# A change to a kernel

A Trainium2 kernel in raw Bass. Each change is traced through the code before it is run; then its result is given, and at the end why.

## The inputs

From the reference program:

~~~python
kernel_name = 'mk_adj_preln_d4_adj_r2_7f5823'
~~~

The reference program's inputs, by name, type and shape:

~~~text
x: float32 [4096, 128]
adj: float32 [4096, 4096]
L0_gnn_weight: float32 [128, 128]
L0_gnn_bias: float32 [128]
L1_gnn_beta: float32 [1]
L2_gnn_W: float32 [128, 128]
L2_gnn_b: float32 [128]
L3_gnn_kernels: float32 [2, 128, 64]
L3_gnn_att_kernels: float32 [2, 128]
~~~

## The kernel

This version passes the check below. Parts that the changes do not touch are left out, as marked.

~~~python
from contextlib import ExitStack
import concourse.bass as bass
from concourse import mybir
P = 128
F = 128
N = 4096
T = N // P
HEADS = 2
FH = F // HEADS
NB = 512
J = N // NB
GRID = P // HEADS
CHUNK = 4
# ... lines 14 to 20 stand in the diff
TINY = 1e-18
F32_MIN = -3.4028234663852886e38
F32_MAX = 3.4028234663852886e38
ALU = mybir.AluOpType
# ... lines 25 to 30 stand in the diff
U8 = mybir.dt.uint8
AX_X = mybir.AxisListType.X
RMAX = bass.bass_isa.ReduceOp.max
RADD = bass.bass_isa.ReduceOp.add
class Tally:
    def __init__(self, sem):
        self.sem, self.n = sem, 0
    def up(self, ins):
        ins.then_inc(self.sem, 1)
        self.n = self.n + 1
        return ins
    def wait(self, eng):
        eng.wait_ge(self.sem, self.n)
class looped:
    def __init__(self, eng, count, *tallies):
        self.eng, self.count, self.tallies = eng, count, tallies
    def __enter__(self):
        self.cm = self.eng.Fori(0, self.count)
        i = self.cm.__enter__()
        self.base = [t.n for t, _ in self.tallies]
        for (t, per), b in zip(self.tallies, self.base):
            t.n = i * per + b
        return i
    def __exit__(self, *exc):
        r = self.cm.__exit__(*exc)
        for (t, per), b in zip(self.tallies, self.base):
            t.n = b + self.count * per
        return r
def build(nc, x, adj_t, w0, b0, beta, w2t, b2, k3, att, out):
    with ExitStack() as ctx:
        def sb(name, shape, dt):
            return ctx.enter_context(nc.sbuf_tensor(name, shape, dt))
        sems = {}
        def sem(name):
            if name not in sems:
# ... lines 66 to 83 stand in the diff
        ring0 = view(41088, 8192, F32).rearrange("p (b c) -> p b c", c=NB)
        STAGES, TQ, NQ = 4, 4, 256
        stage = view(49408, 16384, F32).rearrange("p (s t n) -> p s t n", s=STAGES, n=NQ)
        key_diag = view(41088, 8192, BF16).rearrange("p (t k) -> p t k", k=P)
        slots = view(65792, 512, F32).rearrange("p (b k) -> p b k", b=2)
        keys = view(25728, 4096, F32).rearrange("p (i k) -> p i k", k=KEEP)
        tmp = [view(b, 4096, I32) for b in (0, 4096)]
        tri = view(8192, 512, F32)
        flag = view(8704, 128, F32)
        cnt = view(8832, 128, F32)
        seen = view(8960, 128, F32)
# ... lines 95 to 107 stand in the diff
        tp = view(32768, 16384, F32).rearrange("p (t f) -> p t f", f=F)
        dt_ = view(32768, 16384, F32)
        hp = view(32768, 16640, F32).rearrange("p (t c) -> p t c", c=130)
        gs2 = view(32768, 24704, BF16).rearrange("p (t c) -> p t c", c=SPLIT_W)
# ... lines 112 to 118 stand in the diff
        steps = view(23296, 256, F32).rearrange("p (i h) -> p i h", h=HEADS)
        parts = view(23552, 512, F32)
        rest = view(24064, 512, F32)
# ... lines 122 to 124 left out
        RING = 5
        work3 = [view(b, 4096, F32).rearrange("p (h n) -> p h n", h=HEADS)
                 for b in (16384, 20480, 24576, 28672, 69888)]
# ... lines 128 to 136 stand in the diff
        stats = small[:, 0:192].rearrange("p (i c) -> p i c", c=6)
        mv = small[:, 192:256].rearrange("p (i c) -> p i c", c=2)
        rstd = small[:, 256:288]
        degs = small[:, 288:320]
        degp = small[:, 320:352]
        none = small[:, 352:384]
        normp = small[:, 384:416]
        neg_eps_inv = rstd
        misc = small[:, 416:512]
        eps_col = misc[:, 0:1]
        beta_col = misc[:, 1:2]
        nbeta = misc[:, 2:3]
        rowmax = misc[:, 3:4]
        rinv = misc[:, 4:8]
        zero_col = misc[:, 8:9]
        rowmax2 = misc[:, 27:28]
        trange = misc[:, 9:17]
        tstep = misc[:, 17:19]
        tmin = misc[:, 19:21]
        rinv2 = misc[:, 21:25]
# ... lines 157 to 167 stand in the diff
        zmax = rest[:, 0:HEADS * T].rearrange("p (h i) -> p h i", h=HEADS)
        theta = b2s[:].rearrange("p (h k) -> p h k", h=HEADS)
        cp = view(32768, 16640, F32).rearrange("p (t h c) -> p t h c", h=HEADS, c=FH + 1)
        ps = ctx.enter_context(nc.psum_tensor("ps", [P, 8, NB], F32))
# ... lines 172 to 174 left out
        def spread(a, t, k=1):
# ... lines 176 to 178 left out
            return v[:, bass.ds(t, k), :].rearrange("f o p -> f (o p)")
        def spread4(a, g):
            return a.rearrange("f (p t) -> f t p", t=T)[:, bass.ds(g * 4, 4), :]
        def sums1(b, s):
# ... lines 183 to 189 stand in the diff
            eng.sem_inc(sem("waits_passed"), 1)
        def tile(a, i):
            return a[:, bass.ds(i, 1), :].rearrange("p o f -> p (o f)")
        def col(a, i):
            return a[:, bass.ds(i, 1)]
        def blk(a, j, w=NB):
            return a[:, bass.ds(j * w, w)]
# ... lines 197 to 205 stand in the diff
                for q in range(QT):
                    sp.wait_ge(sem("cast"), b * QT + q + 1)
                    sp.dma_start(stage[:, q % STAGES], adj_spread[:, q * TQ:(q + 1) * TQ, bass.ds(b * NQ, NQ)]
                                 ).then_inc(sem(f"adj_in{q % STAGES}"), 16)
            sp.wait_ge(sem("agg0_used"), 2 + T)
            with nc.allow_non_contiguous_dma(reason="one word per node, once"):
                sp.dma_start(deg_dram.rearrange("(i q) -> q i", q=P), degs).then_inc(sem("deg_out"), 16)
            sp.wait_ge(sem("deg_out"), 16)
            sp.dma_start(degp, deg_dram.rearrange("(p t) -> p t", p=P)).then_inc(sem("deg_in"), 16)
            for u in range(2):
                sp.wait_ge(sem(f"v_stored{u}"), 16 * (T // 2))
# ... lines 217 to 226 stand in the diff
            sp.wait_ge(sem("rowt"), 1)
            sp.dma_start(rows_dram.rearrange("r a h (i q) -> (a h i) r q", q=P), rowt).then_inc(sem("rows_out"), 16)
            sp.wait_ge(sem("rows_out"), 16)
            sp.wait_ge(sem("ones"), 4)
            for h in range(HEADS):
                sp.dma_start(moving[32 * h:32 * h + 3, :], rows_dram[:, 0, h, :]).then_inc(sem("rank_in"), 16)
                sp.dma_start(fixed[32 * h + 3:32 * h + 6, :], rows_dram[:, 1, h, :]).then_inc(sem("rank_in"), 16)
            sp.wait_ge(sem("x3"), 1)
            sp.dma_start(out_rows, xr).then_inc(sem("out_stored"), 16)
            sp.wait_ge(sem("out_stored"), 16)
        def moments(dve, c, src, tiles):
            c.wait(dve)
            for i in tiles:
                c.up(nc.vector.bn_stats(tile(stats, i), tile(src, i)))
        def dve_front(dve, c, tag, src, ring):
# ... lines 242 to 249 left out
            with dve.Fori(0, J // 2) as g2:
                for u in range(2):
                    dve.wait_ge(sem("yt" + tag), g2 * 2 + u + 1)
                    for k in range(4):
                        i = g2 * 8 + u * 4 + k
                        ins = nc.vector.tensor_scalar(ring[:, u, k * F:(k + 1) * F], tile(src, i),
                                                      tile(mv, i)[:, 0:1], col(rstd, i), ALU.subtract, ALU.mult)
                    ins.then_inc(sem("y" + tag), 1)
        def pe_front(pe, tag, ring):
            pe.sem_inc(sem("yt" + tag), 2)
# ... lines 260 to 266 left out
        def act_front(act, tag, dst):
            act.sem_inc(sem("ht" + tag), 2)
            act.wait_ge(sem("var" + tag), 1)
            nc.scalar.activation(rstd, mv[:, :, 1], ACT.Sqrt, bias=eps_col).then_inc(sem("std" + tag), 1)
            with act.Fori(0, J // 2) as g2:
                for u in range(2):
                    act.wait_ge(sem("yt" + tag), g2 * 2 + u + 3)
                    nc.scalar.activation(blk(dst, g2 * 2 + u), ps[:, u, :], ACT.Relu).then_inc(sem("ht" + tag), 1)
        def pe_features(pe, tag, h, w):
            pe.wait_ge(sem("ht" + tag), 2 + J)
            for g2 in range(J // 2):
                for u in range(2):
                    pe.wait_ge(sem("g_read" + tag), g2 * 2 + u + 1)
                    for k in range(4):
                        ins = nc.tensor.matmul(ps[:, 2 + u, k * F:(k + 1) * F], spread(h, g2 * 8 + u * 4 + k), w,
                                               start=True, stop=True)
                    ins.then_inc(sem("g" + tag), 1)
        def act_features(act, tag, ring, dst, scale):
            act.wait_ge(sem("y" + tag), J)
            act.sem_inc(sem("g_read" + tag), 2)
# ... lines 287 to 301 left out
        def dve_features(dve, c, tag, ring, dst):
            dve.sem_inc(sem("part3" + tag), 2)
            dve.wait_ge(sem("y" + tag), J)
            c.up(nc.vector.memset(dst[:, :, 3 * F], 1.0))
            with looped(dve, J // 2, (c, 4)) as g2:
                for u in range(2):
                    r = ring[:, u].rearrange("p (k f) -> p k f", f=F)
                    d = [dst[:, bass.ds(g2 * 8 + u * 4, 4), s * F:(s + 1) * F] for s in range(3)]
                    dve.wait_ge(sem("part1" + tag), g2 * 2 + u + 1)
                    c.up(nc.vector.tensor_tensor(r, r, d[0], ALU.subtract))
# ... lines 312 to 314 left out
                    nc.vector.tensor_tensor(d[2], r, d[1], ALU.subtract).then_inc(sem("part3" + tag), 1)
            c.wait(dve)
            dve.wait_ge(sem("part3" + tag), 2 + J)
            nc.vector.memset(zero_col, 0.0).then_inc(sem("split" + tag), 1)
        def pe_aggregate(pe, i, u, tag, src, width, credit_wait):
            pe.wait_ge(sem("agg" + tag + "_used"), credit_wait)
            for t in range(T):
                ins = nc.tensor.matmul(ps[:, u, 0:width], adj8[:, t, i * P:(i + 1) * P], src[:, t, 0:width],
# ... lines 323 to 325 left out
        def _(pool):
            nc.gpsimd.memset(ident[:], 0.0).then_inc(sem("id0"), 1)
            nc.gpsimd.iota(grid[:], [[1, GRID]], base=0, channel_multiplier=0,
                           allow_small_or_imprecise_dtypes=True).then_inc(sem("id0"), 1)
            pool.wait_ge(sem("id0"), 2)
            nc.gpsimd.affine_select(out=ident[:], in_=ident[:], compare_op=ALU.not_equal, fill=1.0, base=0,
                                    pattern=[[-1, P]], channel_multiplier=1).then_inc(sem("ident"), 1)
            nc.gpsimd.iota(key_col, [[0, 1]], base=P, channel_multiplier=1,
                           allow_small_or_imprecise_dtypes=True).then_inc(sem("key_col"), 1)
            with pool.Fori(0, T // 2) as b:
                for u in range(2):
                    pool.wait_ge(sem("v"), b * 2 + u + 1)
                    pool.dma_start(table[bass.ds((b * 2 + u) * P, P), :], vring[:, u, :]
                                   ).then_inc(sem(f"v_stored{u}"), 16)
            pool.wait_ge(sem("agg0"), T)
# ... lines 341 to 380 stand in the diff
                for t in range(T):
                    pool.wait_ge(sem("pv1"), j * T + t + 1)
                    nc.gpsimd.tensor_scalar(work[:, t % 4, :], inv_bc[:, j * NB:(j + 1) * NB], neg_eps_inv[:, t:t + 1], 1.0,
                                            ALU.mult, ALU.add).then_inc(sem("den1"), 1)
# ... lines 385 to 391 left out
            nc.gpsimd.partition_all_reduce(trange[:, 4:8], trange[:, 0:4], P, RMAX).then_inc(sem("trange_all"), 1)
        @block.scalar
        def _(act):
            act.sem_inc(sem("cast"), STAGES)
# ... lines 396 to 401 left out
            act_front(act, "0", ht0)
            act_features(act, "0", ring0, gs, None)
            casts0(QT // 2, QT)
            with act.Fori(1, QB) as b:
                for q in range(QT):
                    act.wait_ge(sem(f"adj_in{q % STAGES}"), b * (16 * (QT // STAGES)) + 16 * (q // STAGES) + 16)
                    nc.scalar.activation(adj_u8[:, q * TQ:(q + 1) * TQ, bass.ds(b * NQ, NQ)], stage[:, q % STAGES],
                                         ACT.Copy, scale=ONE8).then_inc(sem("cast"), 1)
            act.sem_inc(sem("vt"), 2)
            with act.Fori(0, J // 2) as g2:
                for u in range(2):
                    act.wait_ge(sem("vt_ps"), g2 * 2 + u + 1)
# ... lines 414 to 420 stand in the diff
                    act.wait_ge(sem("mask"), r * 2 + 2)
                    nc.scalar.activation(column[:], adj_u8[:, :, bass.ds(n, 1)].rearrange("p t o -> p (t o)"),
                                         ACT.Copy, scale=1.0 / ONE8).then_inc(sem("column"), 1)
            act_front(act, "1", ht)
            act.sem_inc(sem("hp"), 2)
            with act.Fori(0, J // 2) as g2:
                for u in range(2):
                    act.wait_ge(sem("hp_ps"), g2 * 2 + u + 1)
                    nc.scalar.activation(hp[:, bass.ds(g2 * 8 + u * 4, 4), 0:F],
# ... lines 430 to 433 left out
            act.sem_inc(sem("inv_bc"), 2)
            with act.Fori(0, J // 2) as g2:
# ... lines 436 to 441 left out
            with act.Fori(0, J) as j:
                with act.Fori(0, T // 4) as tt:
# ... lines 444 to 454 left out
            act.sem_inc(sem("cp"), 2)
            with act.Fori(0, T // 4) as g2:
                for u in range(2):
                    t0 = g2 * 4 + u * 2
                    act.wait_ge(sem("cp_ps"), g2 * 2 + u + 1)
                    src = ps[:, 2 + u, 0:2 * (F + 2)].rearrange("p (k f) -> p k f", f=F + 2)
# ... lines 461 to 494 left out
        @block.tensor
        def _(pe):
# ... lines 497 to 503 stand in the diff
                    if i % (NQ // P) == 0:
                        pe.wait_ge(sem("cast"), i // (NQ // P) * QT + STAGES + QT)
# ... lines 506 to 513 left out
            for i in range(T):
                for k in range(CHUNKS):
                    if i * CHUNKS + k >= 4:
                        pe.wait_ge(sem("ranked"), i * CHUNKS + k - 3)
# ... lines 518 to 520 left out
                                               key_diag[:, tt, :], start=True, stop=True)
                    ins.then_inc(sem("key_ps"), 1)
# ... lines 523 to 530 stand in the diff
                for u in range(2):
                    pe.wait_ge(sem("vt"), g2 * 2 + u + 1)
                    for k in range(4):
# ... lines 534 to 543 stand in the diff
                    for half in range(2):
                        pe.wait_ge(sem("mask_used"), r * 2 + half + 1)
                        for t in range(T // 2):
                            tt = half * (T // 2) + t
                            ins = nc.tensor.matmul(ps[:, 4 * half + t // 4, (t % 4) * P:(t % 4 + 1) * P],
                                                   column[:, tt:tt + 1].to_broadcast([P, P]), ident_bf[:],
                                                   start=True, stop=True)
                        ins.then_inc(sem("mask"), 1)
            pe.wait_ge(sem("pooled"), 1)
            for g2 in range(J // 2):
                for u in range(2):
                    pe.wait_ge(sem("x0"), g2 * 2 + u + 1)
                    for k in range(4):
                        ins = nc.tensor.transpose(ps[:, u, k * P:(k + 1) * P], blk(dt_, g2 * 8 + u * 4 + k, P), ident[:])
# ... lines 558 to 560 left out
            for g2 in range(J // 2):
                for u in range(2):
                    pe.wait_ge(sem("hp"), g2 * 2 + u + 1)
                    for k in range(4):
                        ins = nc.tensor.transpose(ps[:, 2 + u, k * F:(k + 1) * F], spread(ht, g2 * 8 + u * 4 + k), ident[:])
                    ins.then_inc(sem("hp_ps"), 1)
            pe.wait_ge(sem("inv"), 1)
            for g in range(J):
                pe.wait_ge(sem("inv_bc"), g + 1)
                for k in range(4):
                    ins = nc.tensor.matmul(ps[:, g % 2, k * P:(k + 1) * P],
                                           normp[:, g * 4 + k:g * 4 + k + 1].to_broadcast([P, P]), ident[:],
# ... lines 573 to 576 left out
            pe.sem_inc(sem("pv1"), 4)
# ... lines 578 to 623 left out
            for g in range(J):
# ... lines 625 to 631 left out
                ins.then_inc(sem("cnt"), 1)
# ... lines 633 to 672 left out
        def _(dve):
            c = Tally(sem("dve_chain"))
            c.up(nc.vector.memset(zero_col, 0.0))
            dve.wait_ge(sem("ident"), 1)
            c.up(nc.vector.tensor_copy(ident_bf[:], ident[:]))
# ... lines 678 to 683 left out
            for t in range(T):
                ins = nc.vector.tensor_scalar(key_diag[:, t, :], ident[:], key_col, float(2 ** t), ALU.mult, ALU.mult)
            ins.then_inc(sem("key_diag"), 1)
            dve.wait_ge(sem("w_in"), 16 * 6)
            dve.sem_inc(sem("agg0_used"), 2)
            m = Tally(sem("match_chain"))
            def add0(i, u, stored, step):
                v = vring[:, u, :]
                if step == 0:
                    dve.wait_ge(sem("agg0"), i + 1)
                    if stored is not None:
                        dve.wait_ge(sem(f"v_stored{u}"), stored)
                    c.up(nc.vector.tensor_reduce(v, ps[:, u, 0:3 * F].rearrange("p (s f) -> p f s", s=3), AX_X, ALU.add))
# ... lines 697 to 703 stand in the diff
            def keep(i, u, k):
                if k == 0:
                    wait_reg(dve, sem("ranked"), i * CHUNKS + CHUNKS)
                if k == 2 * (KEEP // 8) - 1:
# ... lines 708 to 717 left out
            def rank0(i, u, stored, first=False):
                for k in range(CHUNKS):
                    wait_reg(dve, sem("key_ps"), i * CHUNKS + k + 1)
                    nc.vector.max(slots[:, u, k * 8:(k + 1) * 8], ps[:, 4 + k % 4, :]).then_inc(sem("ranked"), 1)
# ... lines 722 to 727 left out
            with looped(dve, T // 2 - 1, (c, 4), (m, 4 * (KEEP // 8))) as b:
                rank0(b * 2 + 2, 0, b * 16 + 16)
                rank0(b * 2 + 3, 1, b * 16 + 16)
            for k in range(2 * (KEEP // 8)):
# ... lines 732 to 734 left out
            c.up(nc.vector.tensor_scalar(none, degs, 0.0, F32_MIN, ALU.is_equal, ALU.mult))
            allk = keys.rearrange("p i k -> p (i k)")
            f0 = tmp[0].bitcast(F32)
            c.wait(dve)
            c.up(nc.vector.tensor_scalar(f0, allk, 0.0, None, ALU.is_gt))
            c.wait(dve)
# ... lines 741 to 842 stand in the diff
                    dve.wait_ge(sem("pooled_ps"), g2 * 2 + u + 1)
                    four = pooled[:, bass.ds(g2 * 8 + u * 4, 4), :].rearrange("p k f -> p (k f)")
                    nc.vector.tensor_tensor(four, four, ps[:, u, :], ALU.max).then_inc(sem("x0"), 1)
                    dve.wait_ge(sem("x0"), g2 * 2 + u + 3)
                    for k in range(4):
                        i = g2 * 8 + u * 4 + k
                        ins = nc.vector.scalar_tensor_tensor(tile(xr, i), tile(pooled, i), col(none, i),
                                                             tile(xr, i), ALU.add, ALU.add)
# ... lines 851 to 856 left out
            for t in range(T):
                c.wait(dve)
                c.up(nc.vector.tensor_tensor_reduce(work[:, 3, 0:F], hp[:, t, 0:F], hp[:, t, 0:F], 1.0, 0.0,
                                                    ALU.mult, ALU.add, normp[:, t:t + 1]))
            c.wait(dve)
            nc.vector.memset(zero_col, 0.0).then_inc(sem("sumsq"), 1)
            c.up(nc.vector.tensor_scalar(nbeta, beta_col, -1.0, None, ALU.mult))
# ... lines 864 to 870 left out
            nc.vector.tensor_scalar(neg_eps_inv, normp, -COS_EPS, None, ALU.mult).then_inc(sem("neg_eps_inv"), 1)
            nc.vector.memset(zero_col, 0.0).then_inc(sem("inv"), 1)
            with dve.Fori(0, J // 2) as g2:
                for u in range(2):
                    dve.wait_ge(sem("inv_bc"), g2 * 2 + u + 3)
                    four = spread4(ht, g2 * 2 + u)
                    nc.vector.tensor_tensor(four, four, spread4(inv_bc, g2 * 2 + u), ALU.mult).then_inc(sem("unit"), 1)
            dve.sem_inc(sem("cos1"), 4)
            dve.sem_inc(sem("x1b"), 2)
            def four_tiles(j, tt):
                def cosines(u):
# ... lines 882 to 885 left out
                    nc.vector.tensor_tensor(w, w, ps[:, u, :], ALU.mult).then_inc(sem("cos1"), 1)
                def masked(u):
                    w = work[:, u, :]
                    dve.wait_ge(sem("exp1"), j * T + tt * 4 + u + 1)
                    nc.vector.tensor_tensor(w, w, adj_u8[:, bass.ds(tt * 4 + u, 1), bass.ds(j * NB, NB)].rearrange(
                        "p o n -> p (o n)"), ALU.mult).then_inc(sem("prob1"), 1)
# ... lines 892 to 930 left out
            nc.vector.memset(zero_col, 0.0).then_inc(sem("deg1"), 1)
# ... lines 932 to 936 left out
            nc.vector.memset(zero_col, 0.0).then_inc(sem("deg_inv"), 1)
# ... lines 938 to 949 left out
            nc.vector.memset(zero_col, 0.0).then_inc(sem("att"), 1)
            dve.sem_inc(sem("agg2_used"), 2)
# ... lines 952 to 974 left out
            nc.vector.tensor_scalar(trange[:, 2:4], trange[:, 2:4], -1.0, None, ALU.mult).then_inc(sem("trange"), 1)
# ... lines 976 to 992 left out
            nc.vector.memset(zero_col, 0.0).then_inc(sem("ind"), 1)
            for g in range(J):
                dve.wait_ge(sem("cnt"), g + 1)
# ... lines 996 to 998 left out
                nc.vector.tensor_reduce(steps[:, 4 * g:4 * g + 4, :], reach.rearrange("p (i h k) -> p i h k", i=4, h=HEADS),
                                        AX_X, ALU.add).then_inc(sem("reach"), 1)
# ... lines 1001 to 1027 left out
            def masked3(g):
# ... lines 1029 to 1031 left out
                nc.vector.scalar_tensor_tensor(w, w, F32_MAX, adj8[:, t:t + 1, j * NB:(j + 1) * NB].to_broadcast(
                    [P, HEADS, NB]), ALU.min, ALU.mult).then_inc(sem("prob3"), 1)
# ... lines 1034 to 1056 left out
            nc.vector.memset(zero_col, 0.0).then_inc(sem("x3"), 1)
# ... lines 1058 to 1081 left out
~~~

## The check

Each version is built for the chip and then run in the instruction-level simulator with its race detector on. The run must end, and the outputs must be finite and agree with the reference within bounds. A version can fail by a data race, a semaphore race, a deadlock, NaN or inf, wrong values, a read of memory that it has not written, or a refusal by the build. The simulator fills memory that was never written with NaN and refuses most reads of bytes that still belong to an earlier tile.

## Change 1, to the kernel above

~~~diff
--- before.py
+++ after.py
@@ -14,7 +14,12 @@
 CHUNKS = T // CHUNK
 KEEP = 32
 KEY0 = 134 * P
-GATHERS = 4
+HEAD = 8
+GROUPS = ((0, HEAD, T), (T - HEAD, 0, HEAD))
+CLASSES = KEEP // 2 + 2
+ROW = KEEP // 2 + 1
+SLOTS = 8
+BODY = 16
 ROOM = 60.0
 LN_EPS = 1e-5
 COS_EPS = 1e-7
@@ -25,6 +30,7 @@
 ACT = mybir.ActivationFunctionType
 F32 = mybir.dt.float32
 BF16 = mybir.dt.bfloat16
+I16 = mybir.dt.int16
 FP8 = mybir.dt.float8e4
 I32 = mybir.dt.int32
 U32 = mybir.dt.uint32
@@ -66,18 +72,20 @@
                 sems[name] = ctx.enter_context(nc.semaphore(name))
             return sems[name]
         rows_dram = nc.dram_tensor("score_rows", (3, 2, HEADS, N), BF16).ap()
-        list_dram = nc.dram_tensor("dense_rows", (2 * N, 1), I32).ap()
+        list_dram = nc.dram_tensor("sorted_lists", (N, ROW), I32).ap()
+        pool_dram = nc.dram_tensor("pooled_rows", (N, F), F32).ap()
         table = nc.dram_tensor("v_table", (N + 1, F), F32).ap()
         deg_dram = nc.dram_tensor("deg_rows", (N,), F32).ap()
         adj8 = sb("adj8", [P, T, N], FP8)
         ONE8 = 56.0
         adj_u8 = adj8[:].bitcast(U8)
-        arena = sb("arena", [P, 73984 // 4], F32)
+        arena = sb("arena", [P, 74000 // 4], F32)
         def view(at, nbytes, dt):
             v = arena[:, at // 4:(at + nbytes) // 4]
             return v if dt == F32 else v.bitcast(dt)
         SPLIT_W = 3 * F + 2
         CP_W = HEADS * (FH + 1)
+        HB = 4 * NB
         x0 = view(0, 16384, F32).rearrange("p (i f) -> p i f", f=F)
         ht0 = view(24704, 16384, F32)
         gs = view(0, 24704, BF16).rearrange("p (t c) -> p t c", c=SPLIT_W)
@@ -95,13 +103,26 @@
         pos = view(9088, 128, I32)
         posf = view(9216, 128, F32)
         ids = view(9344, 128, I32)
-        scan = view(9472, 512, F32).rearrange("p (b w i) -> p b w i", b=2, w=2)
-        tile_max = view(9984, 256, F32).rearrange("p (w i) -> p w i", w=2)
+        turns = view(9472, 128, I32)
+        order = view(9600, 128, F32)
+        ends = view(9728, 128, F32)
+        top = view(9856, 128, F32)
+        word_id = view(9984, 128, F32)
+        last = view(10112, 4, F32)
+        lists_out = view(10240, T * ROW * 4, I32).rearrange("p (i w) -> p i w", w=ROW)
+        turn_of = view(12416, 2048, F32)
+        passed = view(14464, 1024, BF16)
+        CELLS = CLASSES * T
+        spot = [CLASSES * g0 for g0, _, _ in GROUPS] + [CELLS]
+        member = view(16384, CELLS * 4, F32)
+        place = view(18688, CELLS * 4, F32)
         LIST_END = 16
         rows_list = view(0, 16384, I32)[0:1, :]
         pooled = view(16384, 16384, F32).rearrange("p (i f) -> p i f", f=F)
-        index = view(65792, 4096, I32).rearrange("p (i k) -> p i k", k=KEEP)
-        gathered = view(69888, 2048, F32).rearrange("p (s f) -> p s f", f=F)
+        index = view(65792, 4096, I32)
+        flat = view(65792, 4112, I32)
+        gathered = view(69904, SLOTS * 512, F32).rearrange("p (s f) -> p s f", f=F)
+        sorted_rows = view(69904, T * ROW * 4, I32).rearrange("p (i w) -> p i w", w=ROW)
         vring = view(24704, 1024, F32).rearrange("p (b f) -> p b f", b=2)
         xr = view(0, 16384, F32).rearrange("p (i f) -> p i f", f=F)
         ht = view(16384, 16384, F32)
@@ -112,7 +133,8 @@
         vt = view(49408, 16384, F32)
         inv_bc = view(49408, 16384, F32)
         work = view(65792, 8192, F32).rearrange("p (b c) -> p b c", c=NB)
-        junk = view(71936, 2048, U8)
+        w0s = view(66432, 512, F32)
+        b0s = view(66944, 512, F32)
         ind = view(16384, 4096, FP8).rearrange("p (t k) -> p t k", k=P)
         reach = view(20480, 2048, F32)
         rowt = view(22528, 768, BF16).rearrange("p (r q) -> p r q", r=3)
@@ -128,9 +150,7 @@
         flip = view(65792, 4096, F32).rearrange("p (h n) -> p h n", h=HEADS)
         ident = sb("ident", [P, P], F32)
         ident_bf = sb("ident_bf", [P, P], BF16)
-        w0s = sb("w0s", [P, F], F32)
         w2s = sb("w2s", [P, F], F32)
-        b0s = sb("b0s", [P, F], F32)
         b2s = sb("b2s", [P, F], F32)
         k3s = sb("k3s", [P, F + 2], F32)
         small = sb("small", [P, 512], F32)
@@ -157,11 +177,16 @@
         s_col = misc[:, 25:27]
         tneigh = sb("tneigh", [P, T * HEADS], F32)[:].rearrange("p (t h) -> p t h", h=HEADS)
         control = sb("control", [P, 4, T], I32)
-        index_now = sb("index_now", [P, GATHERS], I32)[:]
+        row_ids = control[:, 2, :]
+        turn_tile = sb("turn_tile", [P, N // SLOTS], I32)[0:1, :]
+        index_now = sb("index_now", [P, BODY], I32)[:]
+        rows_flip = small[0:T, 0:P].bitcast(I32)
+        ones_col = misc[:, 30:31]
         best = view(66304, 128, F32)
         key_col = misc[:, 28:29]
         minus_one = misc[:, 29:30]
         column = view(49152, 64, BF16)
+        ones_bf = view(49216, 64, BF16)[:, 0:1]
         grid = sb("grid", [P, GRID], F32)
         part_self = parts[:, 0:HEADS * T].rearrange("p (h i) -> p h i", h=HEADS)
         part_neigh = parts[:, HEADS * T:2 * HEADS * T].rearrange("p (h t) -> p h t", h=HEADS)
@@ -183,7 +208,6 @@
             return ps[:, 4 + 2 * b + s // 2, s % 2 * (NB // 2):(s % 2 + 1) * (NB // 2)]
         QB = N // NQ
         QT = T // TQ
-        HB = 4 * NB
         block = ctx.enter_context(nc.Block())
         def wait_reg(eng, s, value):
             eng.wait_ge(s, value)
@@ -197,9 +221,9 @@
         @block.sync
         def _(sp):
             sp.dma_start(x0, x_rows).then_inc(sem("x0_in"), 16)
-            for dst, src in ((w0s[:], w0), (w2s[:], w2t),
+            for dst, src in ((w0s, w0), (w2s[:], w2t),
                              (k3s[:, 0:F].rearrange("p (h f) -> p h f", h=HEADS), k3.rearrange("h d f -> d h f")),
-                             (b0s[:], b0.partition_broadcast(P)), (b2s[:], b2.partition_broadcast(P)),
+                             (b0s, b0.partition_broadcast(P)), (b2s[:], b2.partition_broadcast(P)),
                              (beta_col, beta.partition_broadcast(P))):
                 sp.dma_start(dst, src).then_inc(sem("w_in"), 16)
             with sp.Fori(0, QB) as b:
@@ -217,10 +241,19 @@
             sp.wait_ge(sem("key_ps"), CHUNKS * T)
             sp.dma_start(tp, table[0:N].rearrange("(p t) f -> p t f", p=P)).then_inc(sem("tp_in"), 16)
             sp.wait_ge(sem("row_put"), 16 * T)
-            sp.dma_start(rows_list, list_dram[0:N].rearrange("n o -> o n")).then_inc(sem("rows_in"), 16)
+            sp.dma_start(sorted_rows.rearrange("p i w -> p (i w)"),
+                         list_dram.rearrange("(q i) w -> q (i w)", q=P)).then_inc(sem("sorted_in"), 16)
+            sp.wait_ge(sem("rows_flip"), 1)
+            sp.wait_ge(sem("control"), 1)
+            far = sp.value_load(control[0:1, 1, 2:3], min_val=0, max_val=N - HEAD * P)
+            sp.dma_start(rows_list[:, 0:N - HEAD * P], rows_flip[0:T - HEAD, :]).then_inc(sem("far_in"), 16)
+            sp.wait_ge(sem("far_in"), 16)
+            sp.dma_start(rows_list[:, bass.ds(far, HEAD * P)], rows_flip[T - HEAD:T, :]).then_inc(sem("rows_in"), 16)
             sp.dma_start(xr[LIST_END:P], x_rows[LIST_END:P]).then_inc(sem("xr_in"), 16)
             sp.wait_ge(sem("pooled"), 1)
             sp.dma_start(xr[0:LIST_END], x_rows[0:LIST_END]).then_inc(sem("xr_in"), 16)
+            sp.wait_ge(sem("pool_put"), 16 * T)
+            sp.dma_start(pooled, pool_dram.rearrange("(i q) f -> q i f", q=P)).then_inc(sem("pooled_in"), 16)
             sp.wait_ge(sem("x1b"), 2 + J)
             sp.dma_start(work[:, 2, 0:HEADS * F], att.rearrange("h f -> (h f)").partition_broadcast(P)
                          ).then_inc(sem("att_in"), 16)
@@ -341,40 +374,41 @@
             nc.gpsimd.memset(tri, 0.0).then_inc(sem("tri0"), 1)
             pool.wait_ge(sem("tri0"), 1)
             pool.dma_start(table[N:N + 1, :], tri[0:1, :]).then_inc(sem("zero_row"), 16)
-            pool.dma_start(list_dram[0:N].rearrange("(p t) o -> p (t o)", p=P), tri[:, 0:T].bitcast(I32)
-                           ).then_inc(sem("zero_row"), 16)
-            pool.wait_ge(sem("zero_row"), 32)
-            nc.gpsimd.affine_select(out=tri, in_=tri, compare_op=ALU.is_ge, fill=1.0, base=0,
-                                    pattern=[[-1, P]], channel_multiplier=1).then_inc(sem("tri"), 1)
+            pool.wait_ge(sem("zero_row"), 16)
+            nc.gpsimd.affine_select(out=tri, in_=tri, compare_op=ALU.is_gt, fill=-1.0, base=0,
+                                    pattern=[[1, P]], channel_multiplier=-1).then_inc(sem("tri"), 1)
             nc.gpsimd.iota(ids, [[P, T]], base=0, channel_multiplier=1).then_inc(sem("ids"), 1)
-            pool.wait_ge(sem("flag"), 1)
-            nc.gpsimd.partition_all_reduce(tile_max[:, 0, :], seen, P, RMAX).then_inc(sem("tile_max"), 1)
-            nc.gpsimd.partition_all_reduce(tile_max[:, 1, :], flag, P, RADD).then_inc(sem("tile_max"), 1)
-            pool.wait_ge(sem("ids"), 1)
+            nc.gpsimd.iota(turn_of, [[1, N // SLOTS]], base=0, channel_multiplier=0,
+                           allow_small_or_imprecise_dtypes=True).then_inc(sem("turn_of"), 1)
+            pool.wait_ge(sem("lists"), 1)
             pool.wait_ge(sem("pos"), 1)
             for i in range(T):
                 pool.indirect_dma_start(list_dram, bass.IndirectOffsetOnAxis(pos[:, i:i + 1].bitcast(U32), 0),
-                                        ids[:, i:i + 1], None).then_inc(sem("row_put"), 16)
+                                        lists_out[:, i, :], None).then_inc(sem("row_put"), 16)
+            pool.wait_ge(sem("turns"), 1)
+            nc.gpsimd.partition_all_reduce(top, seen, P, RMAX).then_inc(sem("top"), 1)
             for u in range(2):
                 pool.wait_ge(sem(f"v_stored{u}"), 16 * (T // 2))
-            pool.wait_ge(sem("index"), 1)
+            pool.wait_ge(sem("flat"), 1)
             pool.wait_ge(sem("control"), 1)
-            with pool.Fori(0, T) as i:
-                turns = pool.value_load(control[0:1, 0, bass.ds(i, 1)], min_val=1, max_val=KEEP // GATHERS)
-                before = pool.value_load(control[0:1, 1, bass.ds(i, 1)], min_val=0, max_val=T * KEEP // GATHERS)
-                with pool.Fori(0, turns) as k:
-                    turn = before + k
-                    for half in range(2):
-                        h = GATHERS // 2
-                        pool.wait_ge(sem("used"), turn * GATHERS + half * h + h)
-                        nc.gpsimd.tensor_copy(index_now[:, half * h:(half + 1) * h],
-                                              index[:, bass.ds(i, 1), bass.ds(k * GATHERS + half * h, h)].rearrange(
-                                                  "p o k -> p (o k)")).then_inc(sem("index_now"), 1)
-                        wait_reg(pool, sem("index_now"), turn * 2 + half + 1)
-                        for s in range(half * h, (half + 1) * h):
-                            pool.indirect_dma_start(gathered[:, s, :], None, table,
-                                                    bass.IndirectOffsetOnAxis(index_now[:, s:s + 1].bitcast(U32), 0)
-                                                    ).then_inc(sem(f"gathered{s}"), 16)
+            rounds = pool.value_load(control[0:1, 1, 0:1], min_val=1, max_val=T * KEEP // BODY)
+            nc.gpsimd.tensor_copy(index_now[:, 0:4], flat[:, 0:4]).then_inc(sem("index_now"), 1)
+            with pool.Fori(0, rounds) as r:
+                for k in range(BODY // 4):
+                    nxt = (k + 1) % 4
+                    nc.gpsimd.tensor_copy(index_now[:, nxt * 4:nxt * 4 + 4], flat[:, bass.ds(r * BODY + (k + 1) * 4, 4)]
+                                          ).then_inc(sem("index_now"), 1)
+                    wait_reg(pool, sem("index_now"), r * 4 + k + 1)
+                    for s in range(k * 4, k * 4 + 4):
+                        wait_reg(pool, sem("used"), r * BODY + s + 1)
+                        pool.indirect_dma_start(gathered[:, s % SLOTS, :], None, table,
+                                                bass.IndirectOffsetOnAxis(index_now[:, s:s + 1].bitcast(U32), 0)
+                                                ).then_inc(sem(f"gathered{s % SLOTS}"), 16)
+            wait_reg(pool, sem("index_now"), rounds * (BODY // 4) + 1)
+            wait_reg(pool, sem("used"), rounds * BODY + SLOTS)
+            for i in range(T):
+                pool.indirect_dma_start(pool_dram, bass.IndirectOffsetOnAxis(row_ids[:, i:i + 1].bitcast(U32), 0),
+                                        pooled[:, i, :], None).then_inc(sem("pool_put"), 16)
             pool.wait_ge(sem("inv_bc"), 2 + J)
             pool.wait_ge(sem("neg_eps_inv"), 1)
             for j in range(J):
@@ -414,7 +448,7 @@
                     nc.scalar.activation(blk(vt, g2 * 2 + u), ps[:, u, :], ACT.Copy).then_inc(sem("vt"), 1)
             act.wait_ge(sem("rows_in"), 16)
             act.wait_ge(sem("control"), 1)
-            count = act.value_load(control[0:1, 2, T - 1:T], min_val=0, max_val=N)
+            count = act.value_load(control[0:1, 1, 1:2], min_val=0, max_val=N)
             with act.If(count > 0):
                 with act.Fori(0, count) as r:
                     n = act.value_load(rows_list[:, bass.ds(r, 1)], min_val=0, max_val=N - 1)
@@ -497,7 +531,7 @@
             pe.wait_ge(sem("ident"), 1)
             pe_front(pe, "0", ring0)
             pe.wait_ge(sem("w_in"), 16 * 6)
-            pe_features(pe, "0", ht0, w0s[:])
+            pe_features(pe, "0", ht0, w0s)
             pe.wait_ge(sem("split0"), 1)
             def aggregate0(i, t0, t1):
                 if t0 == 0:
@@ -523,8 +557,14 @@
                     if i + 1 < T:
                         aggregate0(i + 1, k * CHUNK, (k + 1) * CHUNK)
             pe.wait_ge(sem("tri"), 1)
-            pe.wait_ge(sem("flag"), 1)
-            nc.tensor.matmul(ps[:, 2, 0:T], tri, flag, start=True, stop=True).then_inc(sem("rank"), 1)
+            pe.wait_ge(sem("member"), 1)
+            pe.wait_ge(sem("ranked"), CHUNKS * T)
+            for g in range(2):
+                cells = member[:, spot[g]:spot[g + 1]]
+                nc.tensor.matmul(ps[:, 4 + g, 0:spot[g + 1] - spot[g]], ones_col.to_broadcast([P, P]), cells,
+                                 start=True, stop=True).then_inc(sem("totals"), 1)
+                nc.tensor.matmul(ps[:, 2 + g, 0:spot[g + 1] - spot[g]], tri, cells, start=True, stop=True
+                                 ).then_inc(sem("above"), 1)
             pe.wait_ge(sem("tp_in"), 16)
             pe.wait_ge(sem("agg0_used"), 2 + T)
             for g2 in range(J // 2):
@@ -534,10 +574,13 @@
                         ins = nc.tensor.transpose(ps[:, u, k * P:(k + 1) * P], tile(tp, g2 * 8 + u * 4 + k), ident[:])
                     ins.then_inc(sem("vt_ps"), 1)
             pe.wait_ge(sem("vt"), 2 + J)
+            pe.wait_ge(sem("word_id"), 1)
+            nc.tensor.transpose(ps[0:T, 2, 0:P], word_id, ident[:]).then_inc(sem("flip_ids"), 1)
+            pe.wait_ge(sem("passed"), 1)
+            nc.tensor.matmul(ps[:, 3, :], ones_bf[0:T, :].to_broadcast([T, P]), passed[0:T, :], start=True, stop=True).then_inc(sem("tiles_passed"), 1)
             pe.sem_inc(sem("mask"), 2)
             pe.wait_ge(sem("control"), 1)
-            pe.wait_ge(sem("ranked"), CHUNKS * T)
-            count = pe.value_load(control[0:1, 2, T - 1:T], min_val=0, max_val=N)
+            count = pe.value_load(control[0:1, 1, 1:2], min_val=0, max_val=N)
             with pe.If(count > 0):
                 with pe.Fori(0, count) as r:
                     pe.wait_ge(sem("column"), r + 1)
@@ -697,7 +740,7 @@
                     nc.vector.tensor_copy(col(degs, i), ps[:, u, 3 * F:3 * F + 1]).then_inc(sem("agg0_used"), 1)
                 elif step == 1:
                     c.wait(dve)
-                    c.up(nc.vector.tensor_tensor(v, v, b0s[:], ALU.add))
+                    c.up(nc.vector.tensor_tensor(v, v, b0s, ALU.add))
                 else:
                     c.wait(dve)
                     nc.vector.tensor_scalar(v, v, 0.0, None, ALU.max).then_inc(sem("v"), 1)
@@ -741,102 +784,153 @@
             c.up(nc.vector.tensor_reduce(cnt, f0.rearrange("p (i k) -> p i k", k=KEEP), AX_X, ALU.add))
             c.wait(dve)
             c.up(nc.vector.tensor_tensor(flag, cnt, degs, ALU.is_lt))
+            c.up(nc.vector.memset(ones_col, 1.0))
             c.wait(dve)
             c.up(nc.vector.tensor_tensor(seen, cnt, flag, ALU.mult))
             c.wait(dve)
-            nc.vector.tensor_tensor(seen, cnt, seen, ALU.subtract).then_inc(sem("flag"), 1)
-            flat = index.rearrange("p i k -> p (i k)")
-            c.up(nc.vector.tensor_scalar(flat, allk.bitcast(I32), 16, 7, ALU.logical_shift_right,
+            c.up(nc.vector.tensor_tensor(turns, cnt, seen, ALU.subtract))
+            c.wait(dve)
+            c.up(nc.vector.tensor_scalar(turns, turns, 1.0, None, ALU.add))
+            c.wait(dve)
+            c.up(nc.vector.tensor_scalar(turns, turns, 1, None, ALU.logical_shift_right))
+            c.wait(dve)
+            c.up(nc.vector.scalar_tensor_tensor(order, flag, -float(CLASSES - 1), turns, ALU.mult, ALU.subtract))
+            c.wait(dve)
+            c.up(nc.vector.tensor_scalar(order, order, float(CLASSES - 1), None, ALU.add))
+            c.wait(dve)
+            for g, (g0, i0, i1) in enumerate(GROUPS):
+                cells = member[:, spot[g]:spot[g + 1]].rearrange("p (k i) -> p k i", k=CLASSES)
+                ins = nc.vector.tensor_tensor(
+                    cells, order[:, i0:i1].unsqueeze(1).to_broadcast([P, CLASSES, i1 - i0]),
+                    grid[:, 0:CLASSES].unsqueeze(2).to_broadcast([P, CLASSES, i1 - i0]), ALU.is_equal)
+                if g == 0:
+                    c.up(ins)
+            ins.then_inc(sem("member"), 1)
+            c.up(nc.vector.tensor_scalar(index, allk.bitcast(I32), 16, 7, ALU.logical_shift_right,
                                          ALU.logical_shift_right))
             c.up(nc.vector.tensor_scalar(tmp[0], allk.bitcast(I32), 16, P - 1, ALU.logical_shift_right, ALU.bitwise_and))
             c.wait(dve)
+            for g, (g0, i0, i1) in enumerate(GROUPS):
+                dve.wait_ge(sem("totals"), g + 1)
+                c.up(nc.vector.tensor_tensor_scan(place[:, spot[g]:spot[g + 1]],
+                                                  zero_col.to_broadcast([P, spot[g + 1] - spot[g]]),
+                                                  ps[:, 4 + g, 0:spot[g + 1] - spot[g]], float(g0 * P), ALU.add, ALU.add))
+            c.wait(dve)
+            c.up(nc.vector.tensor_scalar(last, place[:, spot[1] + HEAD - 1:spot[1] + HEAD], -float(N - HEAD * P), None,
+                                         ALU.add))
+            c.up(nc.vector.tensor_copy(control[:, 1, 2:3], place[:, T - HEAD - 1:T - HEAD]))
+            c.wait(dve)
+            c.up(nc.vector.tensor_tensor(control[:, 1, 1:2], last, place[:, T - HEAD - 1:T - HEAD], ALU.add))
+            for g, (g0, i0, i1) in enumerate(GROUPS):
+                dve.wait_ge(sem("above"), g + 1)
+                where = place[:, spot[g]:spot[g + 1]]
+                c.wait(dve)
+                c.up(nc.vector.tensor_tensor(where, where, ps[:, 2 + g, 0:spot[g + 1] - spot[g]], ALU.add))
+            c.wait(dve)
+            c.up(nc.vector.tensor_tensor(place, place, member, ALU.mult))
+            c.wait(dve)
+            for g, (g0, i0, i1) in enumerate(GROUPS):
+                c.up(nc.vector.tensor_reduce(posf[:, i0:i1], place[:, spot[g]:spot[g + 1]].rearrange(
+                    "p (k i) -> p i k", k=CLASSES), AX_X, ALU.add))
+            c.wait(dve)
+            c.up(nc.vector.tensor_copy(pos, posf))
+            c.wait(dve)
+            c.up(nc.vector.tensor_scalar(ends.bitcast(I32), pos, P - 1, None, ALU.bitwise_and))
+            c.up(nc.vector.tensor_scalar(top.bitcast(I32), pos, 7, None, ALU.logical_shift_right))
+            c.wait(dve)
+            nc.vector.scalar_tensor_tensor(pos, ends.bitcast(I32), float(T), top.bitcast(I32), ALU.mult, ALU.add
+                                           ).then_inc(sem("pos"), 1)
             c.up(nc.vector.tensor_scalar(tmp[0], tmp[0], float(T), -float(KEY0 // P), ALU.mult, ALU.add))
             c.wait(dve)
-            c.up(nc.vector.tensor_tensor(flat, flat, tmp[0], ALU.add))
-            c.wait(dve)
-            c.up(nc.vector.tensor_scalar(tmp[1], flat, 0.0, float(N + KEY0 // P), ALU.is_lt, ALU.mult))
-            c.wait(dve)
-            nc.vector.tensor_tensor(flat, flat, tmp[1], ALU.add).then_inc(sem("index"), 1)
-            dve.wait_ge(sem("tile_max"), 2)
-            c.up(nc.vector.tensor_scalar(control[:, 0, :], tile_max[:, 0, :], float(GATHERS - 1), None, ALU.add))
-            c.wait(dve)
-            c.up(nc.vector.tensor_scalar(control[:, 0, :], control[:, 0, :], GATHERS.bit_length() - 1, None,
+            c.up(nc.vector.tensor_tensor(index, index, tmp[0], ALU.add))
+            c.wait(dve)
+            c.up(nc.vector.tensor_scalar(tmp[1], index, 0.0, float(N + KEY0 // P), ALU.is_lt, ALU.mult))
+            dve.wait_ge(sem("ids"), 1)
+            c.up(nc.vector.scalar_tensor_tensor(lists_out[:, :, KEEP // 2], turns, float(N), ids, ALU.mult, ALU.add))
+            c.wait(dve)
+            nc.vector.tensor_tensor(lists_out.bitcast(I16)[:, :, 0:KEEP], index.rearrange("p (i k) -> p i k", k=KEEP),
+                                    tmp[1].rearrange("p (i k) -> p i k", k=KEEP), ALU.add).then_inc(sem("lists"), 1)
+            c.up(nc.vector.memset(ones_bf, 1.0))
+            dve.wait_ge(sem("lists"), 1)
+            c.up(nc.vector.memset(flat, N))
+            dve.wait_ge(sem("sorted_in"), 16)
+            words = sorted_rows[:, :, KEEP // 2]
+            c.up(nc.vector.tensor_scalar(turns, words, N.bit_length() - 1, None, ALU.logical_shift_right))
+            c.up(nc.vector.tensor_scalar(row_ids, words, N - 1, None, ALU.bitwise_and))
+            c.wait(dve)
+            c.up(nc.vector.tensor_copy(word_id, row_ids))
+            nc.vector.tensor_copy(seen, turns).then_inc(sem("turns"), 1)
+            c.wait(dve)
+            nc.vector.memset(zero_col, 0.0).then_inc(sem("word_id"), 1)
+            dve.wait_ge(sem("top"), 1)
+            c.up(nc.vector.tensor_scalar(top, top, 1.0, None, ALU.max))
+            c.wait(dve)
+            c.up(nc.vector.tensor_tensor_scan(ends, zero_col.to_broadcast([P, T]), top, 0.0, ALU.add, ALU.add))
+            c.wait(dve)
+            c.up(nc.vector.tensor_tensor(posf, ends, top, ALU.subtract))
+            c.up(nc.vector.tensor_tensor(order[0:T, :], ends[0:T, :], ident[0:T, 0:T], ALU.mult))
+            c.up(nc.vector.tensor_scalar(turns[:, 0:1], ends[:, T - 1:T], float(BODY // 2 - 1), None, ALU.add))
+            c.wait(dve)
+            c.up(nc.vector.tensor_scalar(control[:, 0, :], posf, 2.0, None, ALU.mult))
+            c.up(nc.vector.tensor_reduce(last[0:T, :], order[0:T, :], AX_X, ALU.add))
+            c.up(nc.vector.tensor_scalar(control[:, 1, 0:1], turns[:, 0:1], (BODY // 2).bit_length() - 1, None,
                                          ALU.logical_shift_right))
-            c.wait(dve)
-            c.up(nc.vector.tensor_scalar(control[:, 0, :], control[:, 0, :], 1.0, None, ALU.max))
-            c.wait(dve)
-            c.up(nc.vector.tensor_copy(scan[:, 0, 0, :], control[:, 0, :]))
-            c.up(nc.vector.tensor_copy(scan[:, 0, 1, :], tile_max[:, 1, :]))
-            a, step = 0, 1
-            while step < T:
+            dve.wait_ge(sem("turn_of"), 1)
+            c.wait(dve)
+            nc.vector.tensor_scalar(passed[0:T, :], turn_of[0:T, :], last[0:T, :], None, ALU.is_ge).then_inc(sem("passed"), 1)
+            for i in range(T):
+                at = dve.value_load(control[0:1, 0, i:i + 1], min_val=0, max_val=(T - 1) * KEEP)
                 c.wait(dve)
-                c.up(nc.vector.tensor_copy(scan[:, 1 - a, :, 0:step], scan[:, a, :, 0:step]))
-                c.up(nc.vector.tensor_tensor(scan[:, 1 - a, :, step:T], scan[:, a, :, step:T], scan[:, a, :, 0:T - step],
-                                             ALU.add))
-                a, step = 1 - a, 2 * step
-            c.wait(dve)
-            c.up(nc.vector.tensor_copy(control[:, 3, :], scan[:, a, 0, :]))
-            c.up(nc.vector.tensor_tensor(control[:, 1, :], scan[:, a, 0, :], control[:, 0, :], ALU.subtract))
-            c.wait(dve)
-            nc.vector.tensor_copy(control[:, 2, :], scan[:, a, 1, :]).then_inc(sem("control"), 1)
-            c.up(nc.vector.tensor_tensor(posf, scan[:, a, 1, :], tile_max[:, 1, :], ALU.subtract))
-            dve.wait_ge(sem("rank"), 1)
-            c.wait(dve)
-            c.up(nc.vector.tensor_tensor(posf, posf, ps[:, 2, 0:T], ALU.add))
-            dve.wait_ge(sem("ids"), 1)
-            c.up(nc.vector.tensor_scalar(cnt, ids, float(N), None, ALU.add))
-            c.wait(dve)
-            c.up(nc.vector.tensor_tensor(posf, posf, cnt, ALU.subtract))
-            c.wait(dve)
-            c.up(nc.vector.tensor_tensor(posf, posf, flag, ALU.mult))
-            c.wait(dve)
-            nc.vector.tensor_tensor(pos, posf, cnt, ALU.add).then_inc(sem("pos"), 1)
+                c.up(nc.vector.tensor_copy(flat[:, bass.ds(at, KEEP)], sorted_rows.bitcast(I16)[:, i, 0:KEEP]))
+            c.wait(dve)
+            nc.vector.memset(zero_col, 0.0).then_inc(sem("flat"), 1)
+            dve.wait_ge(sem("flip_ids"), 1)
+            nc.vector.tensor_copy(rows_flip, ps[0:T, 2, 0:P]).then_inc(sem("rows_flip"), 1)
+            dve.wait_ge(sem("tiles_passed"), 1)
+            c.up(nc.vector.tensor_scalar(turn_tile, ps[0:1, 3, :], float(T - 1), None, ALU.min))
+            c.wait(dve)
+            nc.vector.memset(zero_col, 0.0).then_inc(sem("control"), 1)
             c.up(nc.vector.memset(pooled, 0.0))
             dve.wait_ge(sem("vt"), 2 + J)
             c.up(nc.vector.memset(dt_, 0.0))
             c.wait(dve)
             dve.sem_inc(sem("mask_used"), 2)
-            dve.sem_inc(sem("used"), GATHERS)
+            dve.sem_inc(sem("used"), SLOTS)
             dve.wait_ge(sem("rows_in"), 16)
-            dense = dve.value_load(control[0:1, 2, T - 1:T], min_val=0, max_val=N)
-            every = dve.value_load(control[0:1, 3, T - 1:T], min_val=1, max_val=T * KEEP // GATHERS)
+            dense = dve.value_load(control[0:1, 1, 1:2], min_val=0, max_val=N)
+            rounds = dve.value_load(control[0:1, 1, 0:1], min_val=1, max_val=T * KEEP // BODY)
             def dense_half(r, half):
                 if half:
                     dve.wait_ge(sem("mask_used"), r * 2 + 3)
                 wait_reg(dve, sem("mask"), r * 2 + half + 3)
-                nc.vector.tensor_tensor_reduce(junk, vt[:, half * HB:(half + 1) * HB],
-                                               ps[:, 4 * half:4 * half + 4, :].rearrange("p b n -> p (b n)"), 1.0,
+                shown = ps[:, 4 * half:4 * half + 4, :].rearrange("p b n -> p (b n)")
+                nc.vector.tensor_tensor_reduce(shown, vt[:, half * HB:(half + 1) * HB], shown, 1.0,
                                                rowmax if half else 0.0, ALU.mult, ALU.max,
                                                rowmax2 if half else rowmax).then_inc(sem("mask_used"), 1)
                 if half:
                     n = dve.value_load(rows_list[:, bass.ds(r, 1)], min_val=0, max_val=N - 1)
                     dve.wait_ge(sem("mask_used"), r * 2 + 4)
                     nc.vector.tensor_copy(col(dt_, n), rowmax2).then_inc(sem("row_max"), 1)
-            with dve.Fori(0, T) as i:
-                turns = dve.value_load(control[0:1, 0, bass.ds(i, 1)], min_val=1, max_val=KEEP // GATHERS)
-                before = dve.value_load(control[0:1, 1, bass.ds(i, 1)], min_val=0, max_val=T * KEEP // GATHERS)
-                with dve.Fori(0, turns) as k:
-                    turn = before + k
-                    r = turn >> 1
-                    for s in range(GATHERS):
-                        dve.wait_ge(sem(f"gathered{s}"), turn * 16 + 16)
-                        dve.wait_ge(sem("used"), turn * GATHERS + GATHERS + s)
-                        nc.vector.tensor_tensor(tile(pooled, i), tile(pooled, i), gathered[:, s, :], ALU.max
-                                                ).then_inc(sem("used"), 1)
-                        if s == GATHERS // 2 - 1:
-                            with dve.If(turn < dense * 2):
-                                with dve.If((turn & 1) < 1):
-                                    dense_half(r, 0)
-                                with dve.If((turn & 1) > 0):
-                                    dense_half(r, 1)
-            with dve.If(dense * 2 > every):
-                with dve.If((every & 1) > 0):
-                    dense_half(every >> 1, 1)
-                with dve.Fori((every + 1) >> 1, dense) as r:
-                    dense_half(r, 0)
-                    dense_half(r, 1)
+            with dve.Fori(0, rounds) as r:
+                for s in range(BODY):
+                    if s % 2 == 0:
+                        i = dve.value_load(turn_tile[:, bass.ds(r * (BODY // 2) + s // 2, 1)], min_val=0, max_val=T - 1)
+                    dve.wait_ge(sem(f"gathered{s % SLOTS}"), r * (BODY // SLOTS * 16) + s // SLOTS * 16 + 16)
+                    dve.wait_ge(sem("used"), r * BODY + SLOTS + s)
+                    nc.vector.tensor_tensor(tile(pooled, i), tile(pooled, i), gathered[:, s % SLOTS, :], ALU.max
+                                            ).then_inc(sem("used"), 1)
+                    if s % 4 == 3:
+                        n = r * (BODY // 4) + s // 4
+                        with dve.If(n < dense):
+                            dense_half(n, 0)
+                            dense_half(n, 1)
+            with dve.If(dense > rounds * (BODY // 4)):
+                with dve.Fori(rounds * (BODY // 4), dense) as n:
+                    dense_half(n, 0)
+                    dense_half(n, 1)
             nc.vector.memset(zero_col, 0.0).then_inc(sem("pooled"), 1)
             dve.wait_ge(sem("xr_in"), 32)
+            dve.wait_ge(sem("pooled_in"), 16)
             dve.sem_inc(sem("x0"), 2)
             with dve.Fori(0, J // 2) as g2:
                 for u in range(2):
~~~

### Trace

1. Hunks in order.
 - Constants: `HEAD`=8, `GROUPS`, `CLASSES`=18, `ROW`=17, `SLOTS`=8, `BODY`=16, `I16`.
 - DRAM: `sorted_lists` (4096,17), `pooled_rows`. The arena grows by 16 bytes.
 - Views: `turns`..`place` in 9472..20992, `flat` 65792..69904, `gathered`/`sorted_rows` from 69904, `w0s`/`b0s` moved into the arena.
 - New `turn_tile`, wider `index_now`, `row_ids`, `rows_flip`, `ones_col`, `ones_bf`.
 - SP: `sorted_in`, a two-part `rows_list`, `pooled_in`.
 - Pool: new `tri`, `turn_of`, 17-word scatters, flat gather loop, `pool_put`.
 - PE: `totals`, `above`, `flip_ids`, `tiles_passed` in banks 2 to 5.
 - DVE: counting sort, flat list, unrolled pool loop, dense product written to PSUM.

2. Space. The `adj8` tile takes 131072 and the arena 74000. Small tiles: 512 + 256 + 512 + 512 + 520 + 2048 + 256 + 512 + 2048 + 64 + 256 = 7496. The sum is 212568 against about 212992 usable, and padding of `k3s` and the arena adds 40. The printed allocations fit. The net growth is 16 + 2048 + 48 - 1024 = 1088. Some short ranges are left out, so the total is not wholly closed.

3. Do `w0s` (66432..66944) and `b0s` (66944..67456) survive until their last reads? `slots` ends at 66304 and `best` at 66432; `stage` ends at 65792. The first overlapping write is `index`, after all of `rank0`/`add0` on DVE. PE's `pe_features` read of `w0s` precedes every `agg0`. Closed.

4. The sort. For a flagged row `turns` is (0+1)>>1 = 0, and `order` is -17-0+17 = 0. For cnt=1, order is 16; for cnt=32, turns is 16 and order 1; for cnt=0, order 17. All lie within 18 classes. Group 0 covers tiles 8..31 (432 cells), group 1 tiles 0..7 (144 cells); `spot` = [0,432,576]. Both fit a bank. `tri` keeps 0 where m-p>0 and is -1 elsewhere, so `above` is minus the members at p>=m. The inclusive scan plus that gives the exclusive rank within a cell. Positions are 0..3071 and 3072..4095, with no duplicates.

5. Is `member` complete when PE reads both groups? Only the g=1 instruction increments `member`. The skill page on PSUM calls VectorE strict FIFO, so that increment follows the g=0 instruction. `ones_col` was covered by an intervening `c.wait`. Bank 4 and 5 writes follow `ranked` 256; banks 2 and 3 were last used by features, before `split0`. DVE reads bank 4 only after `totals` 1 while PE goes on to 2, 5, 3: never the same bank.

6. Layout. `pos` becomes (pos&127)*32 + (pos>>7), and SP reads row q*32+i into `sorted_rows[q,i]`, which is position i*128+q. Word 16 is turns*4096+id, at most 69631, exact in fp32; shift 12 and mask 4095 undo it. The first 32 int16 fields hold indices up to 4096 (an empty key gives -134+4230). `lists` and `pos` gate the scatter; `row_put` 512 gates the read.

7. Dense list. Class 0 of group 0 ends at `place[23]`=D0; group 1 gives D1 after subtracting 3072. `count` is D0+D1. SP writes 3072 ids, waits `far_in`, then writes 1024 ids at D0, at most 3072+1024=4096. A [24,128] source feeding [1,3072] has equal element counts; the Trainium skill does not say whether the builder wants equal shapes.

8. `rows_list` covers bytes 0..16383 of partition 0, where `passed`, `turn_of`, `lists_out` and `top` lie. Can any be read later? The list DMAs come after `row_put`, `rows_flip` and `control`. `control` follows `tiles_passed`, hence PE's read of `passed`, and `flip_ids`, hence `word_id`. All closed. `rows_flip` lives in `stats`, next written in the later front, after `rows_in`.

9. Flat list. at = 2*(ends-top), at most 992, and each copy writes 32 values in tile order with `c.wait` between. A later tile starts at or below the earlier copy's end and extends past it, so stale tails are overwritten. The last tile's tail belongs to tile 31, to which `min(T-1)` maps spare turns. rounds = (E+7)>>3, 4..64. `turn_tile` index reaches 63*8+7=511. `flat` prefetch reaches 1024..1027 of 1028, filled by the memset with N.

10. Is `ends` scanned with a settled `zero_col`? The `word_id` memset is followed by the clamp of `top` and a `c.wait` on it; in-order completion closes it. `last[0:T]` takes ends on the diagonal; `turn >= ends[p]` summed over 32 rows gives the tile index. `ones_bf` at 49216 is inside `key_diag` (to 49280), but DVE has by then met every `key_ps`.

11. Gather loop. Does a copy into `index_now` overwrite offsets still being used? Take r=1, k=0: it overwrites columns 4..7, used by positions 4..7. The last wait was position 15's, `used`>=16, so 8 consumed: positions 0..7. For the middle, r=2, k=2: columns 12..15 were positions 28..31; position 39 waited `used`>=40, 32 consumed, 0..31. The margin is exact, zero spare, and closed. The own wait r*4+k+1 is the copy before the newest, right for group k since the initial copy is number 1.

12. Slots. Position 8 waits `used`>=9, so position 0 is consumed and `gathered0`>=16 was met; position 8 then waits 32 on DVE. At most one DMA is in flight per slot semaphore. DVE waits r*32+0+16 and +16 more for s>=8: 16, 32, 48, consistent. `used` on DVE, 8+position, closes the chain on `pooled`.

13. Does `memset(pooled)` hit `vring` (24704..25728) during a store? DVE has waited `sorted_in`, which SP issues only after both `v_stored` waits. Closed. `gathered` over `sorted_rows`: Pool waits `flat` and `control` first, after the last reads.

14. Dense halves. Banks 0-3 and 4-7 alternate; the in-place fp32 PSUM product is a legal write with one PSUM input. Counts: half 0 waits `mask` 2r+3, half 1 `mask_used` 2r+3, copy 2r+4. PE refills half 0 of r+1 at `mask_used` 2r+3, after the product completes. PE enters after `control`, so banks 2 and 3 have been read. The tail loop starts at rounds*4, with none skipped.

15. Return. Pool waits `used` = rounds*16+8, scatters by `row_ids` (all 4096 ids); SP waits `pool_put` 512, reloads; DVE waits `pooled_in`. `dt_` columns use original ids. Circular wait? `pooled` is incremented before DVE waits `xr_in` and `pooled_in`, and Pool's last wait needs only the pool loop. None.

16. No fault is found. The riskiest access is the `index_now` overwrite, closed by `used` at r*BODY+s+1; residual doubts are the hidden allocations and the reshaping DMA. The forecast is a pass.

Verdict before the run: it passes the check (chance of passing: 77 in 100).

### Result

The version passed the check. It also gave the right result on a Trainium2 chip.

## Why change 1 passed

A near version failed with a semaphore race:

~~~text
SemaphoreRace: SP (I-170) waits for semaphore $127 rows_out >= 16, which can be met part-way through SP (I-168) (incremented it to 17): on hardware the wait may pass before all of it has landed.
~~~

From that version to this one:

~~~diff
--- before.py
+++ after.py
@@ -110,5 +110,5 @@
         word_id = view(9984, 128, F32)
         last = view(10112, 4, F32)
-        rows_out = view(10240, T * ROW * 4, I32).rearrange("p (i w) -> p i w", w=ROW)
+        lists_out = view(10240, T * ROW * 4, I32).rearrange("p (i w) -> p i w", w=ROW)
         turn_of = view(12416, 2048, F32)
         passed = view(14464, 1024, BF16)
@@ -381,9 +381,9 @@
             nc.gpsimd.iota(turn_of, [[1, N // SLOTS]], base=0, channel_multiplier=0,
                            allow_small_or_imprecise_dtypes=True).then_inc(sem("turn_of"), 1)
-            pool.wait_ge(sem("rows_out"), 1)
+            pool.wait_ge(sem("lists"), 1)
             pool.wait_ge(sem("pos"), 1)
             for i in range(T):
                 pool.indirect_dma_start(list_dram, bass.IndirectOffsetOnAxis(pos[:, i:i + 1].bitcast(U32), 0),
-                                        rows_out[:, i, :], None).then_inc(sem("row_put"), 16)
+                                        lists_out[:, i, :], None).then_inc(sem("row_put"), 16)
             pool.wait_ge(sem("turns"), 1)
             nc.gpsimd.partition_all_reduce(top, seen, P, RMAX).then_inc(sem("top"), 1)
@@ -847,10 +847,10 @@
             c.up(nc.vector.tensor_scalar(tmp[1], index, 0.0, float(N + KEY0 // P), ALU.is_lt, ALU.mult))
             dve.wait_ge(sem("ids"), 1)
-            c.up(nc.vector.scalar_tensor_tensor(rows_out[:, :, KEEP // 2], turns, float(N), ids, ALU.mult, ALU.add))
-            c.wait(dve)
-            nc.vector.tensor_tensor(rows_out.bitcast(I16)[:, :, 0:KEEP], index.rearrange("p (i k) -> p i k", k=KEEP),
-                                    tmp[1].rearrange("p (i k) -> p i k", k=KEEP), ALU.add).then_inc(sem("rows_out"), 1)
+            c.up(nc.vector.scalar_tensor_tensor(lists_out[:, :, KEEP // 2], turns, float(N), ids, ALU.mult, ALU.add))
+            c.wait(dve)
+            nc.vector.tensor_tensor(lists_out.bitcast(I16)[:, :, 0:KEEP], index.rearrange("p (i k) -> p i k", k=KEEP),
+                                    tmp[1].rearrange("p (i k) -> p i k", k=KEEP), ALU.add).then_inc(sem("lists"), 1)
             c.up(nc.vector.memset(ones_bf, 1.0))
-            dve.wait_ge(sem("rows_out"), 1)
+            dve.wait_ge(sem("lists"), 1)
             c.up(nc.vector.memset(flat, N))
             dve.wait_ge(sem("sorted_in"), 16)
~~~

The easiest break is a new semaphore name. `sem(name)` keeps one semaphore per string (`if name not in sems`), so a reused string joins two protocols.

The string "rows_out" already belongs to SP: the store of `rowt` into `rows_dram` ends `.then_inc(sem("rows_out"), 16)`, then `sp.wait_ge(sem("rows_out"), 16)` guards the loads of `moving` and `fixed`. The near version also put DVE's `.then_inc(sem("rows_out"), 1)` on the list write. The store then starts from 1 and ends at 17, as the message says: "incremented it to 17". The wait for 16 is met after 15 of its 16 increments.

The deciding rule is in the message and in the Trainium skill's DMA page: only the full 16 from a DMA means that all its data has landed. On a chip the loads could read stale score rows; no chip run of the near version is shown.

Here DVE increments `sem("lists")`, and Pool and DVE wait on `sem("lists")` for 1. SP's count starts from 0 again, so 16 means the whole store. The view's rename to `lists_out` changes no address.

The trace's other risks close in the code: `used` at `r * BODY + s + 1` protects `index_now`, and `mask_used` orders the in-place PSUM product.

The trace in hindsight. The forecast was right. Steps 11, 12 and 14 carried it: they recount the reuse of `index_now`, the slots of `gathered` and the mask banks. The gap is in step 6, which says "`lists` and `pos` gate the scatter" without asking whether those strings already name a semaphore; step 16 ranks `index_now` as riskiest and never reaches shared names. The result settles the doubts of steps 2 and 7: the allocations fit, and the build takes the `[24,128]` to `[1,3072]` DMA. Step 2 rested in part on left-out lines, and said so.

To carry over. When a change adds semaphores through a helper that looks them up by string, search the whole kernel for each new string, later phases included: one stray increment of 1, ordered neither after the wait nor after the DMA's own increments, lets a DMA wait for 16 pass before the last part has landed.
